# A change to a kernel

A Trainium2 kernel in raw Bass. Each change is traced through the code before it is run; then its result is given, and at the end why.

## The inputs

From the reference program:

~~~python
kernel_name = 'mk_perceiver_d1_seqx_r2_f82b91'
~~~

The reference program's inputs, by name, type and shape:

~~~text
x: float32 [16, 64, 512]
ctx_1024: float32 [16, 1601, 512]
mask_1x1xSxS2_if1: int32 [1, 1, 64, 1601]
L0_xattn_w_q: float32 [512, 512]
L0_xattn_b_q: float32 [512]
L0_xattn_w_k: float32 [512, 512]
L0_xattn_b_k: float32 [512]
L0_xattn_w_v: float32 [512, 512]
L0_xattn_b_v: float32 [512]
L0_xattn_w_o: float32 [512, 512]
L0_xattn_b_o: float32 [512]
L0_attn_wq: float32 [512, 512]
L0_attn_bq: float32 [512]
L0_attn_wk: float32 [512, 512]
L0_attn_bk: float32 [512]
L0_attn_wv: float32 [512, 512]
L0_attn_bv: float32 [512]
L0_attn_wo: float32 [512, 512]
L0_attn_bo: float32 [512]
L0_attn_rot_cos: float32 [2048, 16]
L0_attn_rot_sin: float32 [2048, 16]
L0_ffn_w_gate: float32 [2048, 512]
L0_ffn_w_up: float32 [2048, 512]
L0_ffn_w_down: float32 [512, 2048]
~~~

## The kernel

This version passes the check below. Parts that the changes do not touch are left out, as marked.

~~~python
from contextlib import ExitStack
import numpy as np
import concourse.bass as bass
import concourse.mybir as mybir
P = 128
B, S, D = 16, 64, 512
H, DK = 16, 32
S2 = 1601
FF = 2048
NC = D // DK
FFN_W = FF * D // 128
KC = D // P
ROWS = B * S
RT = ROWS // P
GROUPS = [range(0, RT // 2), range(RT // 2, RT)]
TILE_AT = [2 * (p % 4) + p // 4 for p in range(RT)]
G = D // P
PAIRS = H // 2
CH = -(-S2 // P)
S2P = S2 + S2 % 2
SB = 4
SW = -(-S2P // (2 * SB)) * 2
S2W = SB * SW
HG = G // 2
VW = D // 2
TILE_CHUNKS = [4, 2, 4, 3]
TILES = len(TILE_CHUNKS)
TILE_OFF = [P * sum(TILE_CHUNKS[:j]) for j in range(TILES)]
TILE_COLS = [min(S2P, TILE_OFF[j] + P * TILE_CHUNKS[j]) - TILE_OFF[j] for j in range(TILES)]
TILE_C0 = [sum(TILE_CHUNKS[:j]) for j in range(TILES)]
TILE_END = [TILE_C0[j] + TILE_CHUNKS[j] for j in range(TILES)]
EARLY_V = range(TILE_C0[2], CH)
LATE_V = range(0, TILE_C0[2])
LAST = CH - 1
PAIRED = S2 % P // S * S
SHARED_FILL = 14
def shared_fills_saved(b):
    return (b + 1) // 2
TILE_ORDER = (2, 0, 1, 3)
def keys_of_tile(j):
    return [("k", j, i) for i in range(HG)]
def value_of(c):
    return ("v", max(j for j in range(TILES) if TILE_C0[j] <= c), c)
FILLS = [keys_of_tile(2) + keys_of_tile(0) + [value_of(c) for c in LATE_V] + keys_of_tile(1) + keys_of_tile(3),
# ... lines 45 to 47 left out
FILL_ENGINES = [["act", "act", "act", "act", "act", "dve", "act", "dve", "act", "dve", "act", "dve", "act", "dve"],
                ["act", "act", "act", "act", "act", "act", "dve", "act", "dve", "act", "dve", "dve", "act", "dve", "act"]]
NF = [len(f) for f in FILLS]
ALL_ENGINES = FILL_ENGINES[0] + FILL_ENGINES[1]
ALL_BANKS = [1, 0, 2, 3, 1, 0, 2, 3, 1, 0, 2, 3, 1, 0] + [1, 0, 3, 2, 1, 0, 3, 2, 1, 3, 1, 1, 0, 2, 3]
TILE_LAST = [max(n for n in range(NF[0]) if FILLS[0][n][1] == j) for j in range(TILES)]
assert FILLS[1][SHARED_FILL][0] == "v" and FILLS[1][SHARED_FILL][2] == LAST and FILL_ENGINES[1][SHARED_FILL] == "act"
assert PAIRED == S and S2 == P * LAST + PAIRED + 1
NE = {e: ALL_ENGINES.count(e) for e in ("act", "dve")}
PARTS = (range(0, 8), range(8, CH))
BANK = 512
BIG = 3.0e38
MASKED = 1.0e9
PADDED = 4.0e9
EPS = 1e-5
QSCALE = float(DK) ** -0.5
MAGIC = 1.5 * 2.0 ** 23
# ... lines 65 to 68 left out
ALU = mybir.AluOpType
ACT = mybir.ActivationFunctionType
AX = mybir.AxisListType
def chunk_rows(c):
    return min(P, S2 - P * c)
class Ring:
    def __init__(self, banks, engines):
        self.banks, self.engines = banks, engines
    def bank(self, n):
        return self.banks[n % len(self.banks)]
    def emptied(self, n):
        return sum(e == self.engines[n] for e in self.engines[:n + 1])
def build(nc, x, ctx, mask, xw_q, xb_q, xw_k, xb_k, xw_v, xb_v, xw_o, xb_o,
          aw_q, ab_q, aw_k, ab_k, aw_v, ab_v, aw_o, ab_o, rot_c, rot_s,
          w_gate, w_up, w_down, out):
    with ExitStack() as whole:
        def sem(name):
            return whole.enter_context(nc.semaphore(name))
        PS = whole.enter_context(nc.psum_tensor("PS", [P, 8, BANK], F32))
        base = -(-nc.sbuf_base // 32) * 32
        size = (nc.sbuf_usable_end - base) // 32 * 32
        whole.enter_context(nc.sbuf_tensor("slab", [P, size], mybir.dt.uint8))
        class Area:
            def __init__(self, start, end=size):
                self.at, self.end = start, end
            def put(self, name, shape, dt=F32):
                n = int(np.prod(shape[1:])) * (2 if dt == BF16 else 4)
                t = nc.alloc_sbuf_tensor_at(name, shape, dt, offset=base + self.at)
                self.at += -(-n // 32) * 32
                assert self.at <= self.end, (name, self.at, self.end)
                return t
# ... lines 100 to 243 left out
        OB = 3
        PRE_FILLS = [("x", t, 0) for t in range(RT)] + [("q", g, h) for g in range(G) for h in range(2)] + [("ends", 0, 0)]
        pre_ring = Ring([0, 1, 2], ["dve" if f[0] == "x" or f[2] else "act" for f in PRE_FILLS])
        pre_at = {f: n for n, f in enumerate(PRE_FILLS)}
        PRE_E = {e: pre_ring.engines.count(e) for e in ("act", "dve")}
        def order_of(s, n):
            return s * NF[0] + n
        def fill_count(b, s, n):
            return b * sum(NF) + (NF[1] + order_of(s, n) + 1) - shared_fills_saved(b)
        def emptied_at(b, o):
            e = ALL_ENGINES[o]
            before = FILL_ENGINES[1].count(e)
            saved = shared_fills_saved(b) if e == "act" else 0
            return emptied[e], b * NE[e] + (before + sum(x == e for x in ALL_ENGINES[:o + 1])) - saved
        def emptied_count(b, s, n):
            if s < 0:
                return emptied_at(b - 1, order_of(1, n))
            return emptied_at(b, order_of(s, n))
        def bank_of(s, n):
            return FB0 + ALL_BANKS[order_of(s, n)]
        def bank_emptied(b, s, n):
            o = order_of(s, n)
            same = [m for m in range(len(ALL_BANKS)) if ALL_BANKS[m] == ALL_BANKS[o]]
            if same[0] < o:
                return emptied_at(b, max(m for m in same if m < o))
            if same[-1] == order_of(1, SHARED_FILL) and not shares(b - 1):
                same.pop()
            return emptied_at(b - 1, same[-1])
        def shares(b):
            return b % 2 == 1
        def per_batch(b, n, value):
            return b * n + value
        def split_products(pe, psum, pairs, ready=None):
            n = len(pairs)
            for i, (lh, ll, rh, rl) in enumerate(pairs):
                if ready:
                    ready(i)
                pe.matmul(psum, lh, rh, start=(i == 0), stop=False)
                pe.matmul(psum, lh, rl, start=False, stop=False)
                last = pe.matmul(psum, ll, rh, start=False, stop=(i == n - 1))
            return last
        def pe_fill(pe, b, s, n, first=False, part_ready=None):
            kind, j, i = FILLS[s][n]
            if s == 1 and (kind, i) == ("k", 0) and not part_ready:
                ready = 2 * TILE_ORDER.index(j) + 2
                pe.wait_ge(hi_ready, per_batch(b, 2 * TILES, 2 * TILES + ready))
# ... lines 290 to 309 left out
        def pe_phase(pe, b, s, fills, rows=None):
            def fill(n):
                if fills:
                    pe_fill(pe, b, s, n)
            def keys_emptied(j):
                for m in range(NF[1 - s]):
                    if FILLS[1 - s][m][0:2] == ("k", j):
                        pe.wait_ge(*emptied_count(b, s - 1, m))
# ... lines 318 to 350 left out
            def weigh(h):
                if h == 0:
                    for e in ("act", "dve"):
                        pe.wait_ge(laid[e], per_batch(b, 16, 8 * (s + 1)))
                    if s == 0:
                        for phase, chunks in ((-1, EARLY_V[-3:]), (0, LATE_V[-2:])):
                            for m in range(NF[phase]):
                                if FILLS[phase][m][0] == "v" and FILLS[phase][m][2] in chunks:
                                    if FILLS[phase][m][2] < LAST or shares(b - 1):
                                        pe.wait_ge(*emptied_count(b, phase, m))
# ... lines 361 to 410 left out
        def copy(eng_name, eng, dst, src):
            if eng_name == "act":
                return eng.activation(dst, src, ACT.Copy)
            return eng.tensor_copy(dst, src)
        def empty_fill(eng_name, eng, b, s, n, first=False):
# ... lines 416 to 420 left out
            if kind == "k":
                g = HG * (1 - s) + i
                if n < 2 and not first:
                    eng.wait_ge(pv_done, per_batch(b, 2 * HG, HG * s + 1))
                dst, src = kT[:, g, TILE_OFF[j]:TILE_OFF[j] + TILE_COLS[j]], src[:, 0:TILE_COLS[j]]
# ... lines 426 to 440 left out
        def split(eng_name, eng, b, j, first=False):
# ... lines 442 to 453 left out
        def split_pair(eng_name, eng, b):
            n = shared_fills_saved(b) + 1
            if eng_name == "act":
                eng.wait_ge(pair_loaded, 32 * n)
                eng.activation(pair_hi[:, :, :], pair_raw[:, :, :], ACT.Copy).then_inc(pair_hi_ready, 1)
            else:
                eng.wait_ge(pair_hi_ready, n)
                eng.tensor_tensor(pair_lo[:, :, :], pair_raw[:, :, :], pair_hi[:, :, :].bitcast(F32),
                                  ALU.subtract).then_inc(pair_lo_ready, 1)
        def lay(eng_name, eng, b, s, i):
            h = 0 if eng_name == "act" else 1
            for part in range(2):
                cs = PARTS[part]
                eng.wait_ge(turned, per_batch(b, 32, 16 * s + 4 * i + 2 * part + h + 1))
                copy(eng_name, eng, probT[i][:, h, cs[0]:cs[-1] + 1, :].rearrange("p c n -> p (c n)"),
                     PS[:, 2 * part + h, 0:len(cs) * S]).then_inc(laid[eng_name], 1)
        def act_phase(act, b, s, fills, tiles):
            def empty(n):
                if fills:
                    empty_fill("act", act, b, s, n)
            def raise_exp(i):
                act.wait_ge(capped, per_batch(b, 8 * SB, 4 * SB * s + 4 * (SB - 1) + i + 2))
                act.activation(prob[i][:, 0:S2W], prob[i][:, 0:S2W], ACT.Exp, scale=-1.0, bias=nmax[:, i, SB - 1:SB],
                               accum_out=rsum[:, i:i + 1]).then_inc(exp_done, 1)
            empty(0)
            empty(1)
            if tiles and s == 1:
                split("act", act, b, 3)
                if shares(b):
# ... lines 483 to 503 left out
            lay("act", act, b, s, 1)
            if tiles and s == 0:
                split("act", act, b, 2)
            lay("act", act, b, s, 2)
            if s == 0:
                empty(8)
            lay("act", act, b, s, 3)
            if tiles and s == 0:
                split("act", act, b, 0)
            if s == 0:
# ... lines 514 to 524 left out
        def copy_q(dve, b, s):
            dve.tensor_tensor(q_now[:, s, :, :], featT[:, HG * s:HG * s + HG, bass.ds(b * S, S)],
                              row_on[:, :].unsqueeze(1).to_broadcast([P, HG, S]), ALU.mult).then_inc(q_ready, 1)
        def dve_phase(dve, b, s, fills, tiles, more, rows=None, moments=None):
            def empty(n):
                if fills:
                    empty_fill("dve", dve, b, s, n)
# ... lines 532 to 543 left out
            def normalise(i):
                dve.wait_ge(exp_done, per_batch(b, 8, 4 * s + i + 1))
                dve.reciprocal(rinv[:, i:i + 1], rsum[:, i:i + 1]).then_inc(rinv_ready, 1)
                dve.wait_ge(rinv_ready, per_batch(b, 8, 4 * s + i + 1))
                dve.tensor_scalar(prob[i][:, 0:S2W], prob[i][:, 0:S2W], rinv[:, i:i + 1], None, ALU.mult).then_inc(prob_ready, 1)
            def take_outputs_of():
                dve.wait_ge(pv_done, per_batch(b, 2 * HG, HG * (s + 1) + 1))
                for h in range(HG):
                    g = HG * s + h
                    dve.tensor_scalar(featT[:, g, bass.ds(b * S, S)], PS[:, OB, S * h:S * h + S],
                                      bv_col[:, g:g + 1], None, ALU.add).then_inc(o_taken, 1)
            for n in range(SB):
                if rows and n == SB - 1:
                    rows(0)
                cap(n)
# ... lines 559 to 614 left out
        def load_tile(sp, b, j):
            cols = slice(TILE_OFF[j], TILE_OFF[j] + TILE_COLS[j])
            src = ctx[b, :, :, cols] if isinstance(b, int) else \
                ctx[bass.ds(b, 1), :, :, cols].rearrange("o p k c -> p (o k) c")
            sp.dma_start(c_raw[j][:, :, :], src).then_inc(c_loaded[j], 16)
        def load_pair(sp, b):
            for i in range(2):
                sp.dma_start(pair_raw[:, :, i * PAIRED:(i + 1) * PAIRED],
                             ctx[b + i, :, :, P * LAST:P * LAST + PAIRED]).then_inc(pair_loaded, 16)
        def place_last_rows(sp, b):
            if b % 2 == 1:
                sp.dma_start(v_sb[0:PAIRED, LAST, :], v_pair[P - PAIRED:P, :]).then_inc(pair_moved, 16)
            sp.dma_start(v_sb[PAIRED:PAIRED + 1, LAST, :], v_ends[b:b + 1, :]).then_inc(end_there, 16)
# ... lines 628 to 649 left out
        LN_STEPS = 7
        def layernorm_moments(dve, tiles, ready, src, stat, step):
            for t in tiles:
                ready(t)
                dve.bn_stats(stat[:, t, :], src[:, t, :]).then_inc(step, 1)
        def layernorm_stats(dve, tiles, ready, src, stat, mv, r, step, sqrt_sem):
            layernorm_moments(dve, tiles, ready, src, stat, step)
            layernorm_scale(dve, tiles, stat, mv, r, step, sqrt_sem)
        def layernorm_scale(dve, tiles, stat, mv, r, step, sqrt_sem):
            before, group = tiles[0], tiles[0] // len(tiles)
            n = before + group * LN_STEPS
            ts = slice(before, before + len(tiles))
            n += len(tiles)
            dve.wait_ge(step, n)
            for t in tiles:
                ins = dve.bn_aggr(mv[:, t, :], stat[:, t, :])
            ins.then_inc(step, 1)
            dve.wait_ge(step, n + 1)
            dve.tensor_scalar(r[0][:, ts], mv[:, ts, 1], EPS, None, ALU.add).then_inc(step, 1)
            dve.wait_ge(sqrt_sem, group + 1)
            dve.reciprocal(r[2][:, ts], r[1][:, ts]).then_inc(step, 1)
            dve.wait_ge(step, n + 3)
            dve.tensor_tensor(r[3][:, ts], r[0][:, ts], r[2][:, ts], ALU.mult).then_inc(step, 1)
            dve.wait_ge(step, n + 4)
            dve.tensor_tensor(r[2][:, ts], r[1][:, ts], r[3][:, ts], ALU.add).then_inc(step, 1)
            dve.wait_ge(step, n + 5)
            dve.tensor_scalar(r[3][:, ts], r[2][:, ts], 0.5, None, ALU.mult).then_inc(step, 1)
            dve.wait_ge(step, n + 6)
            dve.reciprocal(r[4][:, ts], r[3][:, ts]).then_inc(step, 1)
            dve.wait_ge(step, n + 7)
        def layernorm_sqrt(act, tiles, r, step, sqrt_sem):
            before, group = tiles[0], tiles[0] // len(tiles)
            ts = slice(before, before + len(tiles))
            act.wait_ge(step, before + group * LN_STEPS + len(tiles) + 2)
            act.activation(r[1][:, ts], r[0][:, ts], ACT.Sqrt).then_inc(sqrt_sem, 1)
        aw_loaded = {n: sem("aw_loaded_" + n) for n in ("xo", "v", "q", "k", "o", "small")}
        xo_added = sem("xo_added")
        x_again = [sem(f"x_again{u}") for u in range(2)]
        ones_there = sem("ones_there")
        o_added = sem("o_added")
        filled2 = sem("filled2")
        emptied2 = {"act": sem("emptied2_act"), "dve": sem("emptied2_dve")}
        ln2_step, ln2_sqrt, h_ready = sem("ln2_step"), sem("ln2_sqrt"), sem("h_ready")
        ln3_step, ln3_sqrt, h3_ready = sem("ln3_step"), sem("ln3_sqrt"), sem("h3_ready")
        gain_step = sem("gain_step")
        v_stored = [sem(f"v_stored{i}") for i in range(2)]
        terns_of = (tern_gate, tern_up, tern_down)
        v2_ones = sem("v2_ones")
        v2_loaded = [sem(f"v2_loaded{u}") for u in range(2)]
        s2_done, max2_ready, shifted2, exp2_done, rl2_ready = (
            sem(n) for n in ("s2_done", "max2_ready", "shifted2", "exp2_done", "rl2_ready"))
        turned2, pT2_ready, pv2_done, o2_taken = (sem(n) for n in ("turned2", "pT2_ready", "pv2_done", "o2_taken"))
        raw_loaded = [[sem(f"raw_loaded_{n}{half}") for half in range(2)] for n in ("gate", "up", "down")]
        wpart_ready, wsum_ready, wtot_ready, wmean_step = (
            sem(n) for n in ("wpart_ready", "wsum_ready", "wtot_ready", "wmean_step"))
        w_scaled, w_taken, tern_ready = sem("w_scaled"), sem("w_taken"), sem("tern_ready")
        ident_b_ready = sem("ident_b_ready")
        quant_step, rounded, quantised = (sem(n) for n in ("quant_step", "rounded", "quantised"))
        peak_ready, half_rounded = sem("peak_ready"), {e: sem("half_rounded_" + e) for e in ("act", "dve")}
        gquant_step, grounded, gquantised = (sem(n) for n in ("gquant_step", "grounded", "gquantised"))
        stored = sem("stored")
        SMALL_LOADS = [(bias_rep["xo"], xb_o), (bias_rep["v"], ab_v), (bias_rep["o"], ab_o), (bq_c, ab_q),
                       (bk_c, ab_k), (rc, rot_c), (rs, rot_s)]
        SMALLS = len(SMALL_LOADS)
        v_scratch = nc.dram_tensor("v_scratch", [ROWS, D], F32).ap()
        RAW_WEIGHTS = (w_gate, w_up, w_down)
        LAST_KEYS = range(NC // 2 - 2, NC // 2)
        TAIL = [("y", p, "dve") for p in range(RT)] + [("h", p, "act") for p in GROUPS[0]]
        TAIL += [("v", p, "dve") for p in range(3)] + [("h", p, "act") for p in GROUPS[1]] + [("v", 3, "dve")]
        TAIL += [("q", n, "act") for n in range(NC // 2)]
        TAIL += [("k", n, "dve" if n < LAST_KEYS[0] else "act") for n in range(NC // 2)]
        TAIL.insert(TAIL.index(("q", 0, "act")), ("w", 0, "dve"))
        TAIL.insert(TAIL.index(("k", 2, "dve")), ("w", 1, "dve"))
        SHARED = len(TAIL)
        TAIL += [("v", p, "dve") for p in GROUPS[1]]
        TAIL += [("o", p, "act") for p in GROUPS[0]] + [("w", 2, "dve")] + [("z", p, "dve") for p in GROUPS[0]]
        ALONE = len(TAIL)
        TAIL += [("o", p, "act") for p in GROUPS[1]] + [("z", p, "dve") for p in GROUPS[1]]
        TAIL += [("x", p, "act") for p in GROUPS[0]]
        for t in range(RT + 2):
            parts = [[(w, (t, n), e) for w, e in (("gate", "act"), ("up", "dve"))] if t < RT else []
                     for n in range(FF // BANK)]
            TAIL += parts[0]
            if 2 <= t != RT:
                TAIL.append(("down", t - 2, "dve"))
            TAIL += parts[1] + parts[2] + parts[3]
            if t in (3, 4):
                TAIL += [("x", p, "act") for p in GROUPS[1][2 * t - 6:2 * t - 4]]
            if 1 <= t <= RT:
                TAIL += [("g", (t - 1, n), "dve" if t == RT and n else "act") for n in range(2)]
            if t == RT:
                TAIL.append(("down", t - 2, "dve"))
        TAIL_ENGINES = [f[2] for f in TAIL]
        TAIL_BANKS = [4 + n % 4 if n < SHARED else 6 + n % 2 if n < ALONE else (n - ALONE) % 8
                      for n in range(len(TAIL))]
        at2 = {f[:2]: n for n, f in enumerate(TAIL)}
        KV_READ = fill_count(B - 1, 0, NF[0] - 1)
        VALUES_READ = fill_count(B - 1, 0, max(n for n in range(NF[0]) if FILLS[0][n][0] == "v"))
        STEPS = 2 * PAIRS
        OCT = H // 2
        def emptied2_by(n):
            e = TAIL_ENGINES[n]
            return emptied2[e], sum(x == e for x in TAIL_ENGINES[:n + 1])
        def place(st):
            pair, j = divmod(st, 4)
            u, octet = divmod(pair, 2)
            return u, octet, j
        def rows_of(p):
            return slice(TILE_AT[p] * P, TILE_AT[p] * P + P)
        def half_rows(p):
            return slice(p % 4 * P, p % 4 * P + P)
        def fill2(pe, kind, i, half=None):
            n = at2[(kind, i)]
            bank = PS[:, TAIL_BANKS[n], :]
            if half != 1:
                same = [m for m in range(n) if TAIL_BANKS[m] == TAIL_BANKS[n]]
                if same:
                    pe.wait_ge(*emptied2_by(same[-1]))
                elif TAIL_BANKS[n] >= FB0:
                    pe.wait_ge(*emptied_at(B - 1, max(o for o in range(NF[0]) if FB0 + ALL_BANKS[o] == TAIL_BANKS[n])))
            part = range(KC) if half is None else range(2 * half, 2 * half + 2)
            def chunks4(lhs, rhs):
                for k in part:
                    mm = pe.matmul(bank, lhs(k), rhs(k), start=(k == 0), stop=(k == KC - 1))
                return mm
            if kind == "y":
                if i == 0:
                    pe.wait_ge(aw_loaded["xo"], 16)
                if i == RT - 1:
                    pe.wait_ge(o_taken, B * G + 1)
                mm = chunks4(lambda k: featT[:, k, rows_of(i)], lambda k: aw["xo"][:, k, :])
            elif kind == "h":
                pe.wait_ge(h_ready, i + 1)
                for k in range(KC):
                    mm = pe.transpose(bank[:, k * P:(k + 1) * P], h_sb[:, i, k * P:(k + 1) * P], ident[:, :])
            elif kind == "v":
                if i == 0:
                    pe.wait_ge(aw_loaded["v"], 16)
                if half != 1:
                    pe.wait_ge(*emptied2_by(at2[("h", i)]))
                mm = chunks4(lambda k: featT[:, k, rows_of(i)], lambda k: aw["v"][:, k, :])
            elif kind == "w":
                pe.wait_ge(wsum_ready, i + 1)
                pe.wait_ge(ones_there, 1)
                mm = pe.matmul(bank[:, 0:1], ones[:, :], wsum[:, i:i + 1], start=True, stop=True)
            elif kind in ("q", "k"):
                if i == 0:
                    pe.wait_ge(aw_loaded[kind], 16)
                    pe.wait_ge(*emptied2_by(at2[("h", RT - 1)]))
                for cc in range(2):
                    c = 2 * i + cc
                    for k in range(KC):
                        for j in range(4):
                            mm = pe.matmul(bank[32 * j:32 * j + 32, cc * 256:cc * 256 + 256],
                                           aw[kind][:, k, DK * c:DK * c + DK],
                                           featT[:, k, j * 256:(j + 1) * 256],
                                           start=(k == 0), stop=(k == KC - 1))
            elif kind == "o":
                if i in (GROUPS[0][0], GROUPS[1][0]):
                    pe.wait_ge(o2_taken, STEPS // 2 * (i // 4 + 1))
                for k in range(KC):
                    mm = pe.transpose(bank[:, k * P:(k + 1) * P], o_sb[:, i, k * P:(k + 1) * P], ident[:, :])
            elif kind == "z":
                if i == 0:
                    pe.wait_ge(aw_loaded["o"], 16)
                if half != 1:
                    pe.wait_ge(*emptied2_by(at2[("o", i)]))
                mm = chunks4(lambda k: oT[i // 4][:, k, half_rows(i)], lambda k: aw_out[:, k, :])
            elif kind == "x":
                if i == 0:
                    pe.wait_ge(ident_b_ready, 1)
                pe.wait_ge(quantised, i + 1)
                for k in range(KC):
                    mm = pe.transpose(bank.bitcast(BF16)[:, k * P:(k + 1) * P], hq[i][:, k * P:(k + 1) * P],
                                      ident_b[:, :])
            elif kind in ("gate", "up"):
                t, m = i
                w = tern_gate if kind == "gate" else tern_up
                if i == (0, 0):
                    pe.wait_ge(tern_ready, 4 if kind == "gate" else 8)
                if m == 0 and kind == "gate":
                    pe.wait_ge(*emptied2_by(at2[("x", t)]))
                mm = chunks4(lambda k: hqT[t // 4][:, k, half_rows(t)],
                             lambda k: w[:, k * FF + m * BANK:k * FF + (m + 1) * BANK])
            elif kind == "g":
                t, m = i
                pe.wait_ge(gquantised, t + 1 + (m if t == RT - 1 else 0))
                for c in range(8):
                    mm = pe.transpose(bank.bitcast(BF16)[:, c * P:(c + 1) * P],
                                      gq[t % 2][:, (8 * m + c) * P:(8 * m + c + 1) * P], ident_b[:, :])
            else:
                if i == 0:
                    pe.wait_ge(tern_ready, 12)
                for c in range(FF // P) if half is None else range(8 * half, 8 * half + 8):
                    if c % 8 == 0:
                        pe.wait_ge(*emptied2_by(at2[("g", (i, c // 8))]))
                    mm = pe.matmul(bank, gqT[i % 2][:, c, :], tern_down[:, c * D:(c + 1) * D],
                                   start=(c == 0), stop=(c == FF // P - 1))
            if half != 0:
                mm.then_inc(filled2, 1)
        def pe_tail(pe):
            def self_scores(m):
                if m:
                    pe.wait_ge(shifted2, 2 * m)
                else:
                    pe.wait_ge(*emptied2_by(at2[("k", LAST_KEYS[0] - 1)]))
                    pe.wait_ge(*emptied2_by(at2[("k", LAST_KEYS[-1])]))
                u, octet, j0 = place(2 * m)
                for hh in range(OCT):
                    for j in (j0, j0 + 1):
                        for i in range(2):
                            at = ((2 * u + i) * H + OCT * octet + hh) * 4
                            mm = pe.matmul(PS[S * i:S * i + S, j - j0, hh * S:hh * S + S],
                                           q2[DK * j:DK * j + DK, at:at + 4, :].rearrange("p r c -> p (r c)"),
                                           k2[DK * j:DK * j + DK, at:at + 4, :].rearrange("p r c -> p (r c)"),
                                           start=True, stop=True)
                mm.then_inc(s2_done, 1)
            def self_turn(st):
                pe.wait_ge(exp2_done, st + 1)
                if st >= 2:
                    pe.wait_ge(pT2_ready, st - 1)
                src = p2[st % 2][:, :, :].rearrange("p a k -> p (a k)")
                for q in range(4):
                    mm = pe.transpose(PS[:, 2 + st % 2, q * P:(q + 1) * P], src[:, q * P:(q + 1) * P], ident[:, :])
                mm.then_inc(turned2, 1)
            def self_weigh(st):
                u, octet, j = place(st)
                pe.wait_ge(pT2_ready, st + 1)
                if st == 0:
                    pe.wait_ge(v2_ones, 1)
                    for n in range(SHARED - 4, SHARED):
                        if TAIL_BANKS[n] in (4, 5):
                            pe.wait_ge(*emptied2_by(n))
                else:
                    pe.wait_ge(o2_taken, st)
                if st in (0, STEPS // 2):
                    pe.wait_ge(v2_loaded[u], 16 * RT)
                for q in range(4):
                    for par in range(2):
                        for i in range(2):
                            keys = slice(S * par, S * par + S)
                            mm = pe.matmul(PS[S * i:S * i + S, 4 + par, q * (DK + 1):(q + 1) * (DK + 1)],
                                           pT2[st % 2][keys, q, S * i:S * i + S],
                                           v2[keys, u, 2 * j + i, 4 * octet + q, :], start=True, stop=True)
                mm.then_inc(pv2_done, 1)
            def attend(u, fills):
                first, last = STEPS // 2 * u, STEPS // 2 * (u + 1) - 1
                self_scores(first // 2)
                fill2(pe, *fills[0], 0)
                for st in range(first, last + 1):
                    if st % 2 and st < last:
                        self_scores(st // 2 + 1)
                    self_turn(st)
                    if st > first:
                        self_weigh(st - 1)
                    if st != last - 1:
                        h = min(st - first + 1, 7)
                        fill2(pe, *fills[h // 2], h % 2)
            for kind, i, _ in TAIL[RT - 1:SHARED]:
                fill2(pe, kind, i)
            attend(0, [("v", p) for p in GROUPS[1]])
            self_weigh(STEPS // 2 - 1)
            fill2(pe, "o", 0)
            fill2(pe, "o", 1)
            fill2(pe, "o", 2)
            fill2(pe, "o", 3)
            fill2(pe, "w", 2)
            attend(1, [("z", p) for p in GROUPS[0]])
            self_weigh(STEPS - 1)
            for kind, i, _ in TAIL[ALONE:-4]:
                fill2(pe, kind, i)
            fill2(pe, "down", RT - 2, 0)
            fill2(pe, "g", (RT - 1, 0))
            fill2(pe, "g", (RT - 1, 1))
            fill2(pe, "down", RT - 2, 1)
            fill2(pe, "down", RT - 1)
        def act_empty(act, kind, i):
            n = at2[(kind, i)]
            src = PS[:, TAIL_BANKS[n], :]
            act.wait_ge(filled2, n + 1)
            if kind == "h":
                ins = act.activation(featT[:, :, rows_of(i)], src.rearrange("p (k c) -> p k c", k=KC), ACT.Copy)
            elif kind == "q":
                if i == 0:
                    act.wait_ge(gain_step, 4)
                for cc in range(2):
                    c = 2 * i + cc
                    ins = act.activation(q2[:, :, c], src[:, cc * 256:cc * 256 + 256], ACT.Identity,
                                         scale=qgain[:, 0:1], bias=bq_s[:, c:c + 1])
            elif kind == "k":
                for cc in range(2):
                    c = 2 * i + cc
                    ins = act.activation(k2[:, :, c], src[:, cc * 256:cc * 256 + 256], ACT.Identity,
                                         bias=bk_c[:, c:c + 1])
            elif kind == "o":
                if i == 0:
                    act.wait_ge(pv2_done, STEPS // 2)
                ins = act.activation(oT[i // 4][:, :, half_rows(i)], src.rearrange("p (k c) -> p k c", k=KC), ACT.Copy)
            elif kind == "x":
                ins = act.activation(hqT[i // 4][:, :, half_rows(i)],
                                     src.bitcast(BF16)[:, 0:D].rearrange("p (k c) -> p k c", k=KC), ACT.Copy)
            elif kind == "gate":
                t, m = i
                if t >= 2:
                    act.wait_ge(gquantised, t - 1)
                ins = act.activation(gated[t % 2][:, m * BANK:(m + 1) * BANK], src, ACT.Silu,
                                     scale=dq_gate[:, t:t + 1])
            else:
                t, m = i
                ins = act.activation(gqT[t % 2][:, 8 * m:8 * m + 8, :].rearrange("p c r -> p (c r)"),
                                     src.bitcast(BF16), ACT.Copy)
            ins.then_inc(emptied2["act"], 1)
        def act_tail(act):
            def sum_weights(i, q):
                act.wait_ge(raw_loaded[i][q // 2], 16)
                dst = terns_of[i][:, q % 3 * FF:(q % 3 + 1) * FF]
                if q == 3:
                    act.wait_ge(wpart_ready, 4 * i + 1)
                act.activation(dst, raw[:, q * FF:(q + 1) * FF], ACT.Abs,
                               accum_out=wpart[:, i, q:q + 1]).then_inc(wpart_ready, 1)
            def attend(u):
                first, last = STEPS // 2 * u, STEPS // 2 * (u + 1) - 1
                for st in range(first, last + 2):
                    if st <= last:
                        act.wait_ge(shifted2, st + 1)
                        act.activation(p2[st % 2][:, :, :], p2[st % 2][:, :, :], ACT.Exp).then_inc(exp2_done, 1)
                    if st > first:
                        t = st - 1
                        act.wait_ge(turned2, t + 1)
                        if t >= 2:
                            act.wait_ge(pv2_done, t - 1)
                        act.activation(pT2[t % 2][:, :, :].rearrange("p q c -> p (q c)"), PS[:, 2 + t % 2, :],
                                       ACT.Copy).then_inc(pT2_ready, 1)
                    if st in (2, 3, 4, 5):
                        sum_weights(2, st - 2)
            def round_rows(tiles):
                act.wait_ge(quant_step, 7 + 10 * (tiles[0] // 4))
                for p in tiles:
                    row = h3[:, p, :]
                    act.activation(row, row, ACT.Copy, scale=qs[:, p:p + 1], bias=MAGIC).then_inc(rounded, 1)
            layernorm_sqrt(act, GROUPS[0], r2, ln2_step, ln2_sqrt)
            for p in GROUPS[0]:
                act_empty(act, "h", p)
            layernorm_sqrt(act, GROUPS[1], r2, ln2_step, ln2_sqrt)
            for q in range(4):
                sum_weights(0, q)
            for p in GROUPS[1]:
                act_empty(act, "h", p)
            for m in range(NC // 2):
                act_empty(act, "q", m)
                if m >= NC // 2 - 4:
                    sum_weights(1, m - (NC // 2 - 4))
            for m in LAST_KEYS:
                act_empty(act, "k", m)
            attend(0)
            for p in GROUPS[0]:
                act_empty(act, "o", p)
            attend(1)
            for p in GROUPS[1]:
                act_empty(act, "o", p)
            layernorm_sqrt(act, GROUPS[0], r2, ln3_step, ln3_sqrt)
            round_rows(GROUPS[0])
            for p in GROUPS[0]:
                act_empty(act, "x", p)
            layernorm_sqrt(act, GROUPS[1], r2, ln3_step, ln3_sqrt)
            for n in range(at2[("gate", (0, 0))], len(TAIL)):
                kind, i, e = TAIL[n]
                if e != "act":
                    continue
                act_empty(act, kind, i)
                if kind == "gate" and i == (2, 2):
                    round_rows(GROUPS[1][0:2])
                if kind == "gate" and i == (3, 0):
                    round_rows(GROUPS[1][2:4])
                if kind == "gate" and i[0] and i[1] == 0:
                    t = i[0] - 1
                    row = gated[t % 2][:, :]
                    act.wait_ge(grounded, 2 * t + 1)
                    act.activation(row, row, ACT.Copy, scale=qs2[:, t:t + 1], bias=MAGIC).then_inc(grounded, 1)
                if kind == "g" and i == (RT - 2, 1):
                    t = RT - 1
                    row = gated[t % 2][:, FF // 2:FF]
# ... lines 1032 to 1052 left out
        def dve_empty(dve, kind, i):
            n = at2[(kind, i)]
            src = PS[:, TAIL_BANKS[n], :]
            if kind == "y":
                dve.wait_ge(xo_added, i + 1)
            if kind == "v" and i >= 2:
                dve.wait_ge(v_stored[i % 2], 16 * (i // 2))
            if kind == "z":
                dve.wait_ge(o_added, i + 1)
            dve.wait_ge(filled2, n + 1)
            if kind == "v":
                ins = dve.tensor_tensor(vst[i % 2][:, :], src, bias_rep["v"][:, :], ALU.add)
            elif kind == "k":
                for cc in range(2):
                    c = 2 * i + cc
                    ins = dve.tensor_scalar(k2[:, :, c], src[:, cc * 256:cc * 256 + 256], bk_c[:, c:c + 1], None, ALU.add)
            elif kind == "w":
                ins = dve.tensor_scalar(wmean[:, i:i + 1], src[:, 0:1], 1.0 / (FF * D), 1e-5, ALU.mult, ALU.max)
            else:
                ins = dve.tensor_tensor(x_res[:, i, :], src, x_res[:, i, :], ALU.add)
            ins.then_inc(emptied2["dve"], 1)
        def dve_tail(dve):
            def total_weights(i):
                dve.wait_ge(wpart_ready, 4 * i + 4)
                dve.tensor_reduce(wsum[:, i:i + 1], wpart[:, i, :], AX.X, ALU.add).then_inc(wsum_ready, 1)
            def mean_weight(i):
                dve_empty(dve, "w", i)
                dve.wait_ge(*emptied2_by(at2[("w", i)]))
                dve.reciprocal(wscale[:, i:i + 1], wmean[:, i:i + 1]).then_inc(wmean_step, 1)
            def ternary(i, q):
                part = slice(q * FF, (q + 1) * FF)
                dve.wait_ge(w_scaled, 4 * i + q + 1)
                dve.tensor_scalar(terns_of[i][:, part], raw[:, part], -MAGIC, 1.0, ALU.add, ALU.min).then_inc(w_taken, 1)
                dve.wait_ge(w_taken, 4 * i + q + 1)
                dve.tensor_scalar(terns_of[i][:, part], terns_of[i][:, part], -1.0, None,
                                  ALU.max).then_inc(tern_ready, 1)
            def added_rows(first):
                return lambda p: dve.wait_ge(*emptied2_by(at2[(first, p)]))
            def normalise2(tiles):
                layernorm_scale(dve, tiles, st2, mv2, r2, ln2_step, ln2_sqrt)
                for p in tiles:
                    dve.tensor_scalar(h_sb[:, p, :], x_res[:, p, :], mv2[:, p, 0:1], r2[4][:, p:p + 1],
                                      ALU.subtract, ALU.mult).then_inc(h_ready, 1)
            normalise2(GROUPS[0])
            dve_empty(dve, "y", RT - 2)
            dve_empty(dve, "y", RT - 1)
            layernorm_moments(dve, GROUPS[1], added_rows("y"), x_res, st2, ln2_step)
            normalise2(GROUPS[1])
            dve.tensor_tensor(rsq[:, 0:1], rc[:, :], rc[:, :], ALU.mult).then_inc(gain_step, 1)
            dve.tensor_tensor(rsq[:, 1:2], rs[:, :], rs[:, :], ALU.mult).then_inc(gain_step, 1)
            dve.wait_ge(gain_step, 2)
            dve.tensor_scalar(qgain[:, :], rsq[:, 0:1], rsq[:, 1:2], QSCALE, ALU.add, ALU.mult).then_inc(gain_step, 1)
            dve.wait_ge(gain_step, 3)
            dve.tensor_scalar(bq_s[:, :], bq_c[:, :], qgain[:, 0:1], None, ALU.mult).then_inc(gain_step, 1)
            for p in GROUPS[0]:
                dve_empty(dve, "v", p)
            total_weights(0)
            mean_weight(0)
            for q in range(4):
                ternary(0, q)
            for m in range(LAST_KEYS[0]):
                if m == 2:
                    mean_weight(1)
                dve_empty(dve, "k", m)
                if m == 0:
                    total_weights(1)
                if m >= 2:
                    ternary(1, m - 2)
            def take_output2(st):
                u, octet, j = place(st)
                dve.wait_ge(pv2_done, st + 1)
                sums = PS[:, 4:6, 0:4 * (DK + 1)].rearrange("p a (q d) -> p a q d", d=DK + 1)
                rl = rl2[:, st % 2, :].rearrange("p (a q) -> p a q", a=2)
                dve.reciprocal(rl, sums[:, :, :, DK]).then_inc(rl2_ready, 1)
                dve.wait_ge(rl2_ready, st + 1)
                o = o_sb[:, 4 * u + j, OCT * DK * octet:OCT * DK * (octet + 1)].rearrange(
                    "p (q a d) -> p a q d", a=2, d=DK)
                dve.tensor_tensor(o, sums[:, :, :, 0:DK], rl.unsqueeze(3).to_broadcast([P, 2, 4, DK]),
                                  ALU.mult).then_inc(o2_taken, 1)
            def attend(u):
                first, last = STEPS // 2 * u, STEPS // 2 * (u + 1) - 1
                for st in range(first, last + 1):
                    bank = PS[:, st % 2, :].rearrange("p (a k) -> p a k", k=S)
                    dve.wait_ge(s2_done, st // 2 + 1)
                    dve.tensor_reduce(m2[:, st % 2, :], bank, AX.X, ALU.max).then_inc(max2_ready, 1)
                    dve.wait_ge(max2_ready, st + 1)
                    if st >= 2:
                        dve.wait_ge(turned2, st - 1)
                    dve.tensor_tensor(p2[st % 2][:, :, :], bank, m2[:, st % 2, :].unsqueeze(2).to_broadcast([P, 8, S]),
                                      ALU.subtract).then_inc(shifted2, 1)
                    if st - first >= 2:
                        take_output2(st - 2)
                    if st - first in (3, 5, 7):
                        m = (st - first) // 2 - 1
                        dve_empty(dve, "z" if u else "v", m if u else 4 + m)
                        if u:
                            ternary(2, m)
            attend(0)
            take_output2(STEPS // 2 - 2)
            dve_empty(dve, "v", RT - 1)
            take_output2(STEPS // 2 - 1)
            total_weights(2)
            mean_weight(2)
            attend(1)
            take_output2(STEPS - 2)
            dve_empty(dve, "z", 3)
            take_output2(STEPS - 1)
            ternary(2, 3)
            def row_peaks(ts):
                dve.wait_ge(h3_ready, ts.stop)
                dve.tensor_reduce(am[:, ts], h3[:, ts, :], AX.X, ALU.max,
                                  apply_absolute_value=True).then_inc(quant_step, 1)
            def row_scales(ts, base):
                dve.wait_ge(quant_step, base + 1)
                dve.tensor_scalar(am[:, ts], am[:, ts], 1e-5, None, ALU.max).then_inc(quant_step, 1)
                dve.wait_ge(quant_step, base + 2)
                dve.reciprocal(qs[:, ts], am[:, ts]).then_inc(quant_step, 1)
                dve.tensor_scalar(dq[:, ts], am[:, ts], 1.0 / 127.0, None, ALU.mult).then_inc(quant_step, 1)
                dve.wait_ge(quant_step, base + 4)
                dve.tensor_scalar(qs[:, ts], qs[:, ts], 127.0, None, ALU.mult).then_inc(quant_step, 1)
                dve.tensor_scalar(dq_gate[:, ts], dq[:, ts], wmean[:, 0:1], None, ALU.mult).then_inc(quant_step, 1)
                dve.tensor_scalar(dq_up[:, ts], dq[:, ts], wmean[:, 1:2], None, ALU.mult).then_inc(quant_step, 1)
                dve.wait_ge(quant_step, base + 7)
            def normalise3(tiles):
                for p in tiles:
                    dve.tensor_scalar(h3[:, p, :], x_res[:, p, :], mv2[:, p, 0:1], r2[4][:, p:p + 1],
                                      ALU.subtract, ALU.mult).then_inc(h3_ready, 1)
            def quantise(tiles):
                for p in tiles:
                    dve.wait_ge(rounded, p + 1)
                    dve.tensor_scalar(hq[p][:, :], h3[:, p, :], -MAGIC, 127.0, ALU.add, ALU.min).then_inc(quantised, 1)
            def quantise_gated(t):
                dve.wait_ge(grounded, 2 * t + 2)
                if t >= 2:
                    dve.wait_ge(filled2, at2[("g", (t - 2, 1))] + 1)
                dve.tensor_scalar(gq[t % 2][:, :], gated[t % 2][:, :], -MAGIC, 127.0, ALU.add,
                                  ALU.min).then_inc(gquantised, 1)
            layernorm_moments(dve, GROUPS[0], added_rows("z"), x_res, st2, ln3_step)
            layernorm_scale(dve, GROUPS[0], st2, mv2, r2, ln3_step, ln3_sqrt)
            normalise3(GROUPS[0])
            row_peaks(slice(0, 4))
            row_scales(slice(0, 4), 0)
            for p in GROUPS[1][0:2]:
                dve_empty(dve, "z", p)
            layernorm_moments(dve, GROUPS[1][0:2], added_rows("z"), x_res, st2, ln3_step)
            quantise(GROUPS[0])
            for p in GROUPS[1][2:4]:
                dve_empty(dve, "z", p)
            layernorm_moments(dve, GROUPS[1][2:4], added_rows("z"), x_res, st2, ln3_step)
            layernorm_scale(dve, GROUPS[1], st2, mv2, r2, ln3_step, ln3_sqrt)
            for n in range(at2[("gate", (0, 0))], len(TAIL)):
                kind, t, e = TAIL[n]
                if e != "dve":
                    continue
                src = PS[:, TAIL_BANKS[n], :]
                if kind == "g":
                    t, m = t
                    dve.wait_ge(filled2, n + 1)
                    dve.tensor_copy(gqT[t % 2][:, 8 * m:8 * m + 8, :].rearrange("p c r -> p (c r)"),
                                    src.bitcast(BF16)).then_inc(emptied2["dve"], 1)
                    continue
                if kind == "down":
                    dve.wait_ge(filled2, n + 1)
                    dve.scalar_tensor_tensor(out=x_res[:, t, :], in0=src, scalar=dq2[:, t:t + 1],
                                             in1=x_res[:, t, :], op0=ALU.mult, op1=ALU.add).then_inc(emptied2["dve"], 1)
                    continue
                t, i = t
                g = gated[t % 2][:, i * BANK:(i + 1) * BANK]
                dve.wait_ge(*emptied2_by(at2[("gate", (t, i))]))
                dve.wait_ge(filled2, n + 1)
                dve.scalar_tensor_tensor(out=g, in0=src, scalar=dq_up[:, t:t + 1], in1=g, op0=ALU.mult,
                                         op1=ALU.mult).then_inc(emptied2["dve"], 1)
                if t and i == 0:
                    quantise_gated(t - 1)
                if t == 1:
                    row_peaks(slice(4 + i, 5 + i))
                if t == 3 and i == 1:
                    quantise(GROUPS[1][2:4])
                if t in (0, RT - 1):
                    dve.wait_ge(*emptied2_by(n))
                    dve.tensor_reduce(peaks[:, i:i + 1], g, AX.X, ALU.max,
                                      apply_absolute_value=True).then_inc(peak_ready, 1)
                if t == 0 and i < FF // BANK - 1:
                    normalise3(GROUPS[1][i:i + 1])
                if i == FF // BANK - 1:
# ... lines 1238 to 1285 left out
            def load_weights(i, half):
                cols = slice(2 * FF * half, 2 * FF * (half + 1))
                sp.dma_start(raw[:, cols], RAW_WEIGHTS[i][:, cols]).then_inc(raw_loaded[i][half], 16)
# ... lines 1289 to 1295 left out
            def load_values(p):
                u, j = p // 4, p % 4
                sp.wait_ge(v_stored[p % 2], 16 * (p // 2 + 1))
                for par in range(2):
                    sp.dma_start(v2[S * par:S * par + S, u, 2 * j:2 * j + 2, :, 0:DK].rearrange("p i q d -> p (i q) d"),
                                 v_keys[u, par, :, j]).then_inc(v2_loaded[u], 16)
            def store_values(p):
                sp.wait_ge(*emptied2_by(at2[("v", p)]))
                sp.dma_start(v_rows[TILE_AT[p]], vst[p % 2][:, :]).then_inc(v_stored[p % 2], 16)
# ... lines 1305 to 1374 left out
            def w_high(i, count, dst):
                act.wait_ge(w_loaded[i], count)
                act.activation(dst[:, :, :], w_raw[i][:, :, :], ACT.Copy).then_inc(w_hi_ready, 1)
            def empty(n):
                empty_fill("act", act, -1, 1, n, first=True)
            def xq(*fs):
                for f in fs:
                    empty_pre("act", act, f)
# ... lines 1383 to 1423 left out
            def w_low(i, count, dst, hi):
                dve.wait_ge(w_hi_ready, count)
                dve.tensor_tensor(dst[:, :, :], w_raw[i][:, :, :], hi[:, :, :].bitcast(F32),
                                  ALU.subtract).then_inc(w_lo_ready, 1)
            def empty(n):
                empty_fill("dve", dve, -1, 1, n, first=True)
            def xq(*fs):
                for f in fs:
                    empty_pre("dve", dve, f)
            def row_stats(tiles):
                layernorm_stats(dve, tiles, lambda t: dve.wait_ge(x_loaded, 16), x_n, stat, mv, rt_,
                                ln_step, ln_sqrt)
            def normalise_rows(tiles):
                for t in tiles:
                    dve.tensor_scalar(x_n[:, t, :], x_n[:, t, :], mv[:, t, 0:1], rt_[4][:, t:t + 1],
                                      ALU.subtract, ALU.mult).then_inc(x_normed, 1)
            def prepare_mask():
                dve.wait_ge(mask_loaded, 32)
                dve.tensor_scalar(nmask[:, 0:S2], nmask[:, 0:S2].bitcast(I32), 0.0, MASKED, ALU.is_equal,
                                  ALU.mult).then_inc(mask_step, 1)
                dve.wait_ge(mask_step, 1)
                dve.tensor_reduce(any_key[:, :], nmask[:, 0:S2], AX.X, ALU.min).then_inc(mask_step, 1)
                dve.wait_ge(mask_step, 2)
                dve.tensor_scalar(any_key[:, :], any_key[:, :], 0.0, None, ALU.is_equal).then_inc(mask_step, 1)
                dve.wait_ge(mask_step, 3)
                dve.wait_ge(ones_ready, 1)
                dve.tensor_scalar(any_rep[:, :], any_rep[:, :], any_key[:, 0:1], None, ALU.mult).then_inc(capped, 1)
# ... lines 1451 to 1495 left out
        def _(pe):
            def fills(first, last):
                for n in range(first, last + 1):
                    pe_fill(pe, -1, 1, n, first=True)
            def pre_bank(n):
                if n >= 3:
                    e = pre_ring.engines[n - 3]
                    pe.wait_ge(pre_emptied[e], pre_ring.emptied(n - 3))
                return pre_ring.bank(n)
            def turn_rows():
                for t in range(RT):
                    bank = pre_bank(pre_at[("x", t, 0)])
                    pe.wait_ge(x_normed, t + 1)
                    for k in range(KC):
                        mm = pe.transpose(PS[:, bank, k * P:(k + 1) * P], x_n[:, t, k * P:(k + 1) * P], ident[:, :])
                    mm.then_inc(pre_filled, 1)
# ... lines 1512 to 1524 left out
            def half_there(k):
                if k % 2 == 0:
                    for ready in (w_hi_ready, hi_ready, w_lo_ready, lo_ready):
                        pe.wait_ge(ready, k // 2 + 1)
# ... lines 1529 to 1550 left out
            pe_phase(pe, B - 1, 0, True)
            pe_phase(pe, B - 1, 1, False, lambda p, half=None: fill2(pe, "y", p, half))
            pe_tail(pe)
def kernel(**inputs):
# ... lines 1555 to 1557 left out
    def columns(w, k):
        return np.ascontiguousarray(w.T.reshape(k, P, w.shape[0]).transpose(1, 0, 2))
    def by_group(v):
        return np.ascontiguousarray(v.reshape(G, P).T)
    def by_chunk(v):
        return np.ascontiguousarray(np.tile(v.reshape(NC, DK).T, (4, 1)))
    def rows(v):
        return np.ascontiguousarray(np.broadcast_to(v, (P, D)))
    def rotary(r):
        return np.ascontiguousarray(np.tile(np.repeat(r[S], 2), 4).reshape(P, 1))
# ... lines 1568 to 1587 left out
    args = [nc.dram_tensor("in_" + n, v.shape, mybir.dt.from_np(v.dtype), kind="ExternalInput").ap()
            for n, v in laid.items()]
    out = nc.dram_tensor("out_rows", (ROWS, D), F32, kind="ExternalOutput").ap()
# ... lines 1591 to 1594 left out
~~~

## The check

Each version is built for the chip and then run in the instruction-level simulator with its race detector on. The run must end, and the outputs must be finite and agree with the reference within bounds. A version can fail by a data race, a semaphore race, a deadlock, NaN or inf, wrong values, a read of memory that it has not written, or a refusal by the build. The simulator fills memory that was never written with NaN and refuses most reads of bytes that still belong to an earlier tile.

## Change 1, to the kernel above

~~~diff
--- before.py
+++ after.py
@@ -724,7 +724,8 @@
         TAIL += [("v", p, "dve") for p in GROUPS[1]]
         TAIL += [("o", p, "act") for p in GROUPS[0]] + [("w", 2, "dve")] + [("z", p, "dve") for p in GROUPS[0]]
         ALONE = len(TAIL)
-        TAIL += [("o", p, "act") for p in GROUPS[1]] + [("z", p, "dve") for p in GROUPS[1]]
+        TAIL += [("o", p, "act") for p in GROUPS[1][0:3]] + [("z", 4, "dve"), ("o", RT - 1, "act")]
+        TAIL += [("z", p, "dve") for p in GROUPS[1][1:4]]
         TAIL += [("x", p, "act") for p in GROUPS[0]]
         for t in range(RT + 2):
             parts = [[(w, (t, n), e) for w, e in (("gate", "act"), ("up", "dve"))] if t < RT else []
@@ -805,8 +806,7 @@
                                            featT[:, k, j * 256:(j + 1) * 256],
                                            start=(k == 0), stop=(k == KC - 1))
             elif kind == "o":
-                if i in (GROUPS[0][0], GROUPS[1][0]):
-                    pe.wait_ge(o2_taken, STEPS // 2 * (i // 4 + 1))
+                pe.wait_ge(o2_taken, STEPS // 2 * (i // 4) + 5 + i % 4)
                 for k in range(KC):
                     mm = pe.transpose(bank[:, k * P:(k + 1) * P], o_sb[:, i, k * P:(k + 1) * P], ident[:, :])
             elif kind == "z":
@@ -894,7 +894,8 @@
                 mm.then_inc(pv2_done, 1)
             def attend(u, fills):
                 first, last = STEPS // 2 * u, STEPS // 2 * (u + 1) - 1
-                self_scores(first // 2)
+                if u == 0:
+                    self_scores(first // 2)
                 fill2(pe, *fills[0], 0)
                 for st in range(first, last + 1):
                     if st % 2 and st < last:
@@ -908,15 +909,18 @@
             for kind, i, _ in TAIL[RT - 1:SHARED]:
                 fill2(pe, kind, i)
             attend(0, [("v", p) for p in GROUPS[1]])
+            fill2(pe, "o", 0)
             self_weigh(STEPS // 2 - 1)
-            fill2(pe, "o", 0)
+            self_scores(STEPS // 4)
             fill2(pe, "o", 1)
             fill2(pe, "o", 2)
             fill2(pe, "o", 3)
             fill2(pe, "w", 2)
             attend(1, [("z", p) for p in GROUPS[0]])
+            for kind, i, _ in TAIL[ALONE:ALONE + 3]:
+                fill2(pe, kind, i)
             self_weigh(STEPS - 1)
-            for kind, i, _ in TAIL[ALONE:-4]:
+            for kind, i, _ in TAIL[ALONE + 3:-4]:
                 fill2(pe, kind, i)
             fill2(pe, "down", RT - 2, 0)
             fill2(pe, "g", (RT - 1, 0))
@@ -942,8 +946,8 @@
                     ins = act.activation(k2[:, :, c], src[:, cc * 256:cc * 256 + 256], ACT.Identity,
                                          bias=bk_c[:, c:c + 1])
             elif kind == "o":
-                if i == 0:
-                    act.wait_ge(pv2_done, STEPS // 2)
+                if i in (GROUPS[0][0], GROUPS[1][0]):
+                    act.wait_ge(pv2_done, STEPS // 2 * (i // 4 + 1))
                 ins = act.activation(oT[i // 4][:, :, half_rows(i)], src.rearrange("p (k c) -> p k c", k=KC), ACT.Copy)
             elif kind == "x":
                 ins = act.activation(hqT[i // 4][:, :, half_rows(i)],
@@ -1140,6 +1144,9 @@
                         dve.wait_ge(turned2, st - 1)
                     dve.tensor_tensor(p2[st % 2][:, :, :], bank, m2[:, st % 2, :].unsqueeze(2).to_broadcast([P, 8, S]),
                                       ALU.subtract).then_inc(shifted2, 1)
+                    if u and st == first:
+                        total_weights(2)
+                        mean_weight(2)
                     if st - first >= 2:
                         take_output2(st - 2)
                     if st - first in (3, 5, 7):
@@ -1151,8 +1158,6 @@
             take_output2(STEPS // 2 - 2)
             dve_empty(dve, "v", RT - 1)
             take_output2(STEPS // 2 - 1)
-            total_weights(2)
-            mean_weight(2)
             attend(1)
             take_output2(STEPS - 2)
             dve_empty(dve, "z", 3)
~~~

### Trace

1. The hunks, in order.
   - `TAIL` after `ALONE` becomes o4,o5,o6,z4,o7,z5,z6,z7, which moves z4 from bank 4 to bank 3 and o7 from bank 3 to bank 4.
   - The "o" fill waits `o2_taken` at `8*(i//4)+5+i%4` for every tile.
   - `attend` on PE issues its first scores only for u=0.
   - On PE, o0 goes before `self_weigh(7)`, `self_scores(4)` goes before o1, and o4..o6 go before `self_weigh(15)`.
   - `act_empty` waits `pv2_done` for o0 and also for o4.
   - DVE moves `total_weights(2)` and `mean_weight(2)` from before `attend(1)` into its step 8.

2. Fill numbering. `filled2` is compared with `n+1`, so PE must issue in `TAIL` order. After `ALONE` it issues o4,o5,o6, then `self_weigh(15)` (which does not touch `filled2`), then `TAIL[ALONE+3:-4]` = z4,o7,z5 and so on. Before it: v4..v7, o0, o1..o3, w2, z0..z3, as listed. ACT empties o4..o7 and DVE z4..z7, so `emptied2_by` counts agree for each engine. Eight entries remain before x0, so the later indices stand.

3. Is 5+i%4 enough for each transpose? STEPS=16. `place(st)` gives step 0 (u0, octet 0, j0), step 4 (u0, octet 1, j0), step 7 (u0, octet 1, j3), step 12 (u1, octet 1, j0). Row tile `4*u+j` is complete after steps 8u+j and 8u+4+j, so `o2_taken` must be 8u+5+j: 5,6,7,8 and 13,14,15,16. These are exactly the waits. Only DVE increments it, one step at a time, so no other increment can meet a wait.

4. Early o0. PE waits 5, which DVE raises in `take_output2(4)` at st=6. Its bank (6 or 7, alternating) last held v6, and DVE empties v6 at st=7 (st-first=7 gives m=2). DVE needs nothing from weigh 7 to get there: v6 was filled by h=5 at st=4. Concurrent DVE writes go to `o_sb` tiles 2 and 3, not tile 0. o1 reuses v7's bank; v7 is emptied after `take_output2(6)`, which needs `pv2_done` 7 from weigh 6. No cycle so far.

5. Does ACT's wait on `pv2_done` 8 in o0 block PE? PE issues o0, then weigh 7, which needs `pT2_ready` 8 (raised in ACT's `attend(0)` before o0) and `o2_taken` 7. So 8 arrives. o2 needs o0 emptied and comes later on PE. That closes.

6. Moved `self_scores(4)`: it waits `shifted2` 8, so banks 0 and 1 have been read for steps 6 and 7. It raises `s2_done` to 5, which DVE's st=8 requires (8//2+1=5). `attend(1)` skips its own copy, so m=4 is issued once; m=5 follows at st=9.

7. Could the moved `total_weights(2)` deadlock? PE's w2 waits `wsum_ready` 3, now raised only after DVE's shift of step 8. That shift needs `s2_done` 5, issued on PE before o1 and w2, and `turned2` 7, already issued. DVE then blocks in `dve_empty(w,2)` until w2 is filled, which needs o1..o3: `o2_taken` 8 was reached before DVE's `attend(1)`, and ACT empties o0..o2 without needing DVE. Had the scores stayed behind w2 there would be a cycle; `self_scores(STEPS // 4)` breaks it.
   z1 reuses w2's bank and begins at st=9 (h=2); DVE empties w2 at st=8. `ternary(2,0)` at st=11 still follows `mean_weight(2)`. DVE's empty order stays v7, w2, z0. The engine that scales `raw` and raises `w_scaled` is in left-out lines; the mean merely comes later.

8. Bank 0 for o4 and bank 1 for o5. `fill2` finds no earlier entry in those banks, so the order must come from elsewhere. Their last readers are DVE's subtractions of steps 14 and 15. PE's `self_turn(15)` waits `exp2_done` 16; ACT's Exp 15 waits `shifted2` 16. `self_turn(15)` is ahead of o4 on PE, so both banks are released.

9. Bank 2 for o6: last used by turn 14, read by ACT into `pT2`. `self_weigh(14)`, in `attend(1)` at st=15, waits `pT2_ready` 15, ahead of o6. Bank 3, now z4's, was read by ACT for step 15; `self_weigh(15)` waits `pT2_ready` 16 and stands before z4.

10. Bank 4, now o7's, and bank 5 for z5: the attention outputs of step 15 are read there by DVE. o7 waits `o2_taken` 16, raised by the last instruction of `take_output2(15)`; z5 follows o7 on PE. Had z4 kept bank 4 ahead of o7 it would have raced with that read. DVE empties z4 before `quantise(GROUPS[0])`, so x3 is not blocked.

11. End of `attend(1)` as a cycle check. o6 waits 15: `take_output2(14)` needs `pv2_done` 15 from weigh 14, already issued. Then DVE empties z3, whose second half (h=7) PE issues at st=15 ahead of o4. `self_weigh(15)` waits 15 also and raises 16. ACT's o4 waits `pv2_done` 16, while z4, which needs o4 emptied, stands after weigh 15. DVE's `take_output2(15)` then raises 16 for o7. Every chain ends.

12. Does the earlier `oT` write overlap a live buffer? The areas of `oT`, `pT2` and `v2` are in left-out lines. The old o4 came after weigh 15 on PE; that order is now restored by `act.wait_ge(pv2_done, 16)` at o4, with ACT in order for o5..o7. What newly runs beside it is DVE's z3 empty and `take_output2(15)`, touching `x_res`, `rl2`, `o_sb` and PSUM. Beside o0 it includes `vst` and `o_sb` tile 3. `vst` is read later by the store DMA, so an overlap with `oT[0]` is not plausible, though the layout is unseen.
    Later `h3` writes wait `ln3_sqrt`, which ACT raises after emptying o7, so the transposes have finished reading `o_sb`.

13. Operands are unchanged in shape, dtype and engine; transposes still write whole fp32 banks. The Trainium skill's PSUM page says a collision goes by bank and quadrant, and steps 8 to 10 order each bank's reader before the new writer. The riskiest new access is o4..o6 ahead of `self_weigh(15)`: `self_turn(15)`'s wait, `pT2_ready` 15 and the added `pv2_done` 16 close it. The forecast is a pass, with the unseen memory layout as the remaining doubt.

Verdict before the run: it passes the check (chance of passing: 87 in 100).

### Result

The version passed the check. It also gave the right result on a Trainium2 chip.

## Why change 1 passed

A near version failed with a data race:

~~~text
RaceCondition: Single-core race (core 0)
WRITE(oT1_175) without proper synchronization with prior op READ(v2_141) which is PE instruction #14509, but this WRITE is only synchronized with PE instructions through #14504.
Prior Instruction I-22655 :  PE Matmult wait:S[o2_taken]>=15 out=[dt.float32@PS_set+2048:[[4096, 64], [1, 33]]] in=[dt.float32@v2_141_set+3828:[[4224, 64], [1, 33]], dt.float32@pT2_1_157_set:[[512, 64], [1, 64]]] start_tensor_calc=True stop_tensor_calc=True tile_size=(64, 64) tile_position=(0, 0) 
[cut]
~~~

From that version to this one:

~~~diff
--- before.py
+++ after.py
@@ -947,6 +947,6 @@
                                          bias=bk_c[:, c:c + 1])
             elif kind == "o":
-                if i == 0:
-                    act.wait_ge(pv2_done, STEPS // 2)
+                if i in (GROUPS[0][0], GROUPS[1][0]):
+                    act.wait_ge(pv2_done, STEPS // 2 * (i // 4 + 1))
                 ins = act.activation(oT[i // 4][:, :, half_rows(i)], src.rearrange("p (k c) -> p k c", k=KC), ACT.Copy)
             elif kind == "x":
~~~

The place most easily broken is the copying of o4 to o6 into `oT[1]`. The change issues `TAIL[ALONE:ALONE + 3]`, that is o4, o5 and o6, before `self_weigh(STEPS - 1)`. ACT's wait on `filled2` for o4 therefore no longer covers that weigh.

The near version lacks only the wait's second case, and it fails: a write of `oT1` is not ordered after a PE read of `v2`. The prior matmul waits `o2_taken` >= 15 and writes at +2048 = 4*512, bank 4, so it is in `self_weigh(15)`. The message does not name the writer; o4's or o5's copy is likely. It shows that `oT1` and `v2` share bytes, a layout that is not printed.

The line that keeps order is `act.wait_ge(pv2_done, STEPS // 2 * (i // 4 + 1))`: 16 at o4. `self_weigh(15)`'s last matmul makes the sixteenth increment, and o5 to o7 follow on ACT. The Trainium skill says that matmuls complete in program order, so the earlier reads are done too. PE can reach that weigh, since it needs only `pT2_ready` 16 and `o2_taken` 15, neither held by o4's copy.

In the original kernel, PE order put weigh 15 before o4, so `filled2` covered it. The rule comes from the code; the overlap comes from the message.

The trace in hindsight. The forecast was right. Step 12 decided it: it asked whether the early `oT` write meets a live buffer, named `v2` among the candidates, and closed it with `pv2_done` 16. Step 11 showed that this wait cannot stall PE.

Recounted: `SHARED` is 38, so o0 is entry 42 in bank 6, after v6, and w2 is entry 46 in bank 6, with z1 next there. The `o2_taken` thresholds are 5 to 8 and 13 to 16.

Step 12 rested on an unseen layout and guessed that a `vst` overlap is "not plausible". Step 7 left the raiser of `w_scaled` unseen. The passing runs showed no fault from either. The claims that z4 in bank 4 ahead of o7 would race, and that scores behind w2 would deadlock, are not run.

To carry over. When a producer's fills move ahead of another PE group, the consumer's wait on those fills stops covering that group's reads; check that its write into possibly shared SBUF bytes comes behind a wait that covers the group, such as one on the group's own completion semaphore or on a fill that PE issues after the group.
